# Per-phase semaphore lifetime helper and the hidden-layer handshake of the tail, in a two-layer cross-attention kernel

A Trainium2 kernel in raw Bass, reviewed for correctness before it was run.

## The reference

~~~python
import numpy as np
import jax
import jax.numpy as jnp
def _softmax(x, axis=-1):
    return jax.nn.softmax(x, axis=axis)
def _gelu(x):
    return jax.nn.gelu(x, approximate=True)
def _silu(x):
    return jax.nn.silu(x)
def _sigmoid(x):
    return jax.nn.sigmoid(x)
def _layernorm(x, axis=-1, eps=1e-05):
    m = jnp.mean(x, axis=axis, keepdims=True)
    v = jnp.var(x, axis=axis, keepdims=True)
    return (x - m) / jnp.sqrt(v + eps)
def _scatter_add(tgt, idx, src, axis=0):
    return tgt.at[idx].add(src)
def _segment_sum(src, seg, n):
    return jax.ops.segment_sum(src, seg, n)
kernel_name = 'mk_xattn_seq_d2_seqx_r2_90470f'
def setup_inputs(seed: int=0):
    np.random.seed(seed)
    _w = jnp.asarray
    def _rec_inputs():
        import jax
        import jax.numpy as jnp
        _rk = jax.random.key(seed)
        x = -0.0003929 + 0.9999 * jax.random.normal(jax.random.fold_in(_rk, 1), (1, 4096, 512), jnp.float32)
        _lenS = 4096 - jax.random.randint(jax.random.fold_in(_rk, 7), (1,), 0, max(1, 4096 // 4) + 1, jnp.int32)
        _lenS2 = 3202 - jax.random.randint(jax.random.fold_in(_rk, 8), (1,), 0, max(1, 3202 // 4) + 1, jnp.int32)
        _ctx_1024P = jax.random.normal(jax.random.fold_in(_rk, 11), (1, 16, 512), jnp.float32)
        _ctx_1024c = jax.random.dirichlet(jax.random.fold_in(_rk, 511), 0.3 * jnp.ones((16,), jnp.float32), (1, 3202))
        _ctx_1024t = jnp.einsum('bsk,bkd->bsd', _ctx_1024c, _ctx_1024P)
        _ctx_1024t = _ctx_1024t * jax.lax.rsqrt(jnp.mean(jnp.square(_ctx_1024t)) + 1e-12) * 0.953939
        ctx_1024 = 2.81802e-05 + 1.00001 * (_ctx_1024t + 0.3 * jax.random.normal(jax.random.fold_in(_rk, 611), (1, 3202, 512), jnp.float32))
        return (x, ctx_1024)
    x, ctx_1024 = _rec_inputs()
    def _L0_xattn_setup():
        import jax, jax.numpy as jnp
        import numpy as np
        B, L, D = (32, 256, 512)
        H, DK, DV = (8, 16, 16)
        def _xavier(key, shape):
            fan_in, fan_out = (shape[0], shape[1])
            std = (2.0 / (fan_in + fan_out)) ** 0.5
            return std * jax.random.normal(key, shape, dtype=jnp.float32)
        key = jax.random.key(seed)
        ks = jax.random.split(key, 11)
        return {'Q': jax.random.normal(ks[0], (B, L, D), jnp.float32), 'K': jax.random.normal(ks[1], (B, L, D), jnp.float32), 'V': jax.random.normal(ks[2], (B, L, D), jnp.float32), 'W_q': _xavier(ks[3], (D, H * DK)), 'W_k': _xavier(ks[4], (D, H * DK)), 'W_v': _xavier(ks[5], (D, H * DV)), 'W_o': _xavier(ks[6], (H * DV, D)), 'w1': _xavier(ks[7], (D, D)), 'b1': jnp.zeros((D,), jnp.float32), 'w2': _xavier(ks[8], (D, D)), 'b2': jnp.zeros((D,), jnp.float32)}
    _L0_xattn_all = _L0_xattn_setup()
    _L0_xattn_in = {k: v for k, v in _L0_xattn_all.items() if k in ('W_q', 'W_k', 'W_v', 'W_o', 'w1', 'b1', 'w2', 'b2')}
    del _L0_xattn_all
    def _L1_xattn_setup():
        import jax, jax.numpy as jnp
        import numpy as np
        D = 512
        H = 16
        HD = D // H
        DFF = 4 * D
        LN_EPS = 1e-05
        def layernorm(x, gamma, beta):
            mu = jnp.mean(x, axis=-1, keepdims=True)
            var = jnp.mean(jnp.square(x - mu), axis=-1, keepdims=True)
            return (x - mu) * jax.lax.rsqrt(var + LN_EPS) * gamma + beta
        key = jax.random.key(seed)
        ks = jax.random.split(key, 10)
        B, Nq, Nk = (2, 1024, 1024)
        s = 0.02
        return {'q_x': jax.random.normal(ks[0], (B, Nq, D), jnp.float32), 'kv_x': jax.random.normal(ks[1], (B, Nk, D), jnp.float32), 'Wq': jax.random.normal(ks[2], (D, D), jnp.float32) * s, 'Wkv': jax.random.normal(ks[3], (2 * D, D), jnp.float32) * s, 'Wo': jax.random.normal(ks[4], (D, D), jnp.float32) * s, 'bo': jnp.zeros((D,), jnp.float32), 'ln_q_g': jnp.ones((D,), jnp.float32), 'ln_q_b': jnp.zeros((D,), jnp.float32), 'ln_kv_g': jnp.ones((D,), jnp.float32), 'ln_kv_b': jnp.zeros((D,), jnp.float32), 'W1': jax.random.normal(ks[5], (DFF, D), jnp.float32) * s, 'b1': jnp.zeros((DFF,), jnp.float32), 'W2': jax.random.normal(ks[6], (D, DFF), jnp.float32) * s, 'b2': jnp.zeros((D,), jnp.float32)}
    _L1_xattn_all = _L1_xattn_setup()
    _L1_xattn_in = {k: v for k, v in _L1_xattn_all.items() if k in ('Wq', 'Wkv', 'Wo', 'bo', 'ln_q_g', 'ln_q_b', 'ln_kv_g', 'ln_kv_b', 'W1', 'b1', 'W2', 'b2')}
    del _L1_xattn_all
    return {'x': x, 'ctx_1024': ctx_1024, 'L0_xattn_W_q': _L0_xattn_in['W_q'], 'L0_xattn_W_k': _L0_xattn_in['W_k'], 'L0_xattn_W_v': _L0_xattn_in['W_v'], 'L0_xattn_W_o': _L0_xattn_in['W_o'], 'L0_xattn_w1': _L0_xattn_in['w1'], 'L0_xattn_b1': _L0_xattn_in['b1'], 'L0_xattn_w2': _L0_xattn_in['w2'], 'L0_xattn_b2': _L0_xattn_in['b2'], 'L1_xattn_Wq': _L1_xattn_in['Wq'], 'L1_xattn_Wkv': _L1_xattn_in['Wkv'], 'L1_xattn_Wo': _L1_xattn_in['Wo'], 'L1_xattn_bo': _L1_xattn_in['bo'], 'L1_xattn_ln_q_g': _L1_xattn_in['ln_q_g'], 'L1_xattn_ln_q_b': _L1_xattn_in['ln_q_b'], 'L1_xattn_ln_kv_g': _L1_xattn_in['ln_kv_g'], 'L1_xattn_ln_kv_b': _L1_xattn_in['ln_kv_b'], 'L1_xattn_W1': _L1_xattn_in['W1'], 'L1_xattn_b1': _L1_xattn_in['b1'], 'L1_xattn_W2': _L1_xattn_in['W2'], 'L1_xattn_b2': _L1_xattn_in['b2']}
def reference(x, ctx_1024, L0_xattn_W_q, L0_xattn_W_k, L0_xattn_W_v, L0_xattn_W_o, L0_xattn_w1, L0_xattn_b1, L0_xattn_w2, L0_xattn_b2, L1_xattn_Wq, L1_xattn_Wkv, L1_xattn_Wo, L1_xattn_bo, L1_xattn_ln_q_g, L1_xattn_ln_q_b, L1_xattn_ln_kv_g, L1_xattn_ln_kv_b, L1_xattn_W1, L1_xattn_b1, L1_xattn_W2, L1_xattn_b2):
    import jax
    import jax.numpy as jnp
    def _L0_xattn_ref(Q, K, V, W_q, W_k, W_v, W_o, w1, b1, w2, b2):
        import jax, jax.numpy as jnp
        import numpy as np
        B, L, D = (32, 256, 512)
        H, DK, DV = (8, 16, 16)
        def _xavier(key, shape):
            fan_in, fan_out = (shape[0], shape[1])
            std = (2.0 / (fan_in + fan_out)) ** 0.5
            return std * jax.random.normal(key, shape, dtype=jnp.float32)
        b, lq, _ = Q.shape
        lk = K.shape[1]
        Qh = (Q @ W_q).reshape(b, lq, H, DK)
        Kh = (K @ W_k).reshape(b, lk, H, DK)
        Vh = (V @ W_v).reshape(b, lk, H, DV)
        scale = 1.0 / jnp.sqrt(jnp.float32(DK))
        scores = jnp.einsum('bqhd,bkhd->bhqk', Qh, Kh) * scale
        attn = jax.nn.softmax(scores, axis=-1)
        ctx = jnp.einsum('bhqk,bkhd->bqhd', attn, Vh).reshape(b, lq, H * DV)
        attn_out = ctx @ W_o
        X = Q + attn_out
        h = jax.nn.relu(X @ w1.T + b1)
        ffn_out = h @ w2.T + b2
        return ffn_out + X
    def _L1_xattn_ref(q_x, kv_x, Wq, Wkv, Wo, bo, ln_q_g, ln_q_b, ln_kv_g, ln_kv_b, W1, b1, W2, b2):
        import jax, jax.numpy as jnp
        import numpy as np
        D = 512
        H = 16
        HD = D // H
        DFF = 4 * D
        LN_EPS = 1e-05
        def layernorm(x, gamma, beta):
            mu = jnp.mean(x, axis=-1, keepdims=True)
            var = jnp.mean(jnp.square(x - mu), axis=-1, keepdims=True)
            return (x - mu) * jax.lax.rsqrt(var + LN_EPS) * gamma + beta
        B, Nq, _ = q_x.shape
        Nk = kv_x.shape[1]
        scale = HD ** (-0.5)
        q = layernorm(q_x, ln_q_g, ln_q_b) @ Wq.T
        kv = layernorm(kv_x, ln_kv_g, ln_kv_b) @ Wkv.T
        q = q.reshape(B, Nq, H, HD).transpose(0, 2, 1, 3)
        kv = kv.reshape(B, Nk, 2, H, HD).transpose(2, 0, 3, 1, 4)
        k, v = (kv[0], kv[1])
        attn = jnp.einsum('bhqd,bhkd->bhqk', q, k) * scale
        attn = jax.nn.softmax(attn, axis=-1)
        out = jnp.einsum('bhqk,bhkd->bhqd', attn, v)
        out = out.transpose(0, 2, 1, 3).reshape(B, Nq, D)
        x = q_x + out @ Wo.T + bo
        h = jax.nn.silu(x @ W1.T + b1)
        x = x + h @ W2.T + b2
        return x
    x = _L0_xattn_ref(x, ctx_1024, ctx_1024, L0_xattn_W_q, L0_xattn_W_k, L0_xattn_W_v, L0_xattn_W_o, L0_xattn_w1, L0_xattn_b1, L0_xattn_w2, L0_xattn_b2)
    x = _L1_xattn_ref(x, ctx_1024, L1_xattn_Wq, L1_xattn_Wkv, L1_xattn_Wo, L1_xattn_bo, L1_xattn_ln_q_g, L1_xattn_ln_q_b, L1_xattn_ln_kv_g, L1_xattn_ln_kv_b, L1_xattn_W1, L1_xattn_b1, L1_xattn_W2, L1_xattn_b2)
    return x
_drawn_inputs = setup_inputs
def setup_inputs(seed=0):
    import zlib
    import numpy as np
    out = dict(_drawn_inputs(seed))
    spreads = {'L0_xattn_b1': (0.0, 0.1),
     'L0_xattn_b2': (0.0, 0.1),
     'L1_xattn_bo': (0.0, 0.1),
     'L1_xattn_ln_q_g': (1.0, 0.6),
     'L1_xattn_ln_q_b': (0.0, 0.8),
     'L1_xattn_ln_kv_g': (1.0, 0.6),
     'L1_xattn_ln_kv_b': (0.0, 0.532),
     'L1_xattn_b1': (0.0, 0.1),
     'L1_xattn_b2': (0.0, 0.1)}
    factors = {'L1_xattn_Wq': 8.0}
    for name, (base, spread) in spreads.items():
        noise = np.random.default_rng([zlib.crc32(name.encode()), seed]).standard_normal(out[name].shape)
        drawn = base * np.exp(spread * noise) if base else spread * noise
        out[name] = jnp.asarray(drawn.astype(out[name].dtype))
    for name, factor in factors.items():
        out[name] = (out[name] * factor).astype(out[name].dtype)
    return out
~~~

## The kernel before

This version deadlocked:

~~~text
DeadlockException: Deadlock detected!
simulate(): machine quiescent with 33 timeline(s) still parked — deadlock:
  core 0 I-11399: parked on SemWait { wait: SyncWait { sync_type: semaphore, id: 197, ant_name: Some("t0_dve_steps"), wait_mode: sem_ge_reg, wait_value: None, wait_reg: Some("SP_tmp_11396") }, receive_overhead_ns: 0 }
  core 0 I-11476: parked on SemWait { wait: SyncWait { sync_type: semaphore, id: 199, ant_name: Some("t0_y_done"), wait_mode: sem_ge_reg, wait_value: None, wait_reg: Some("DVE_tmp_11441") }, receive_overhead_ns: 7 }
  core 0 I-11477: parked on DeviceAcquire { device: Engine { engine: DVE, component: WAIT_STAGE }, role: OTHER, parts: DeviceParts { mask: 65535, mode: 0 } }
  core 0 I-11478: parked on DeviceAcquire { device: Engine { engine: DVE, component: WAIT_STAGE }, role: OTHER, parts: DeviceParts { mask: 65535, mode: 0 } }
  core 0 I-11479: parked on DeviceAcquire { device: Engine { engine: DVE, component: WAIT_STAGE }, role: OTHER, parts: DeviceParts { mask: 65535, mode: 0 } }
  core 0 I-11480: parked on DeviceAcquire { device: Engine { engine: DVE, component: WAIT_STAGE }, role: OTHER, parts: DeviceParts { mask: 65535, mode: 0 } }
  core 0 I-11495: parked on SemWait { wait: SyncWait { sync_type: semaphore, id: 200, ant_name: Some("t0_hp_done0"), wait_mode: sem_ge_reg, wait_value: None, wait_reg: Some("Activation_tmp_11492") }, receive_overhead_ns: 4 }
[cut]
~~~

~~~python
from contextlib import ExitStack
import concourse.bass as bass
from concourse import mybir
F32 = mybir.dt.float32
F32R = mybir.dt.float32r
ALU = mybir.AluOpType
ACT = mybir.ActivationFunctionType
AX = mybir.AxisListType
P = 128
D = 512
KT = D // P
T = 4096
NB = 512
S = 3202
ST = -(-S // P)
SPAD = ST * P
LN_EPS = 1e-5
def f32(ap):
    return ap.bitcast(F32)
class Step:
    def __init__(self, sem, base=0):
        self.sem, self.base, self.k = sem, base, 0
    def inc(self, ins):
        self.k += 1
        ins.then_inc(self.sem, 1)
        return self.k
def split_weights(nc, ctx, name, jobs):
    PIECE = 2048
    pieces = []
    for src, hi, lo in jobs:
        for c in range(0, src.shape[1], PIECE):
            e = min(c + PIECE, src.shape[1])
            pieces.append((src[:, c:e], hi[:, c:e], lo[:, c:e], e - c))
    with ExitStack() as inner:
        stage = inner.enter_context(nc.sbuf_tensor(f"{name}_stage", [P, 2, PIECE], F32))
        loaded = [ctx.enter_context(nc.semaphore(f"{name}_loaded{i}")) for i in range(2)]
        hi_done = ctx.enter_context(nc.semaphore(f"{name}_hi_done"))
        lo_done = ctx.enter_context(nc.semaphore(f"{name}_lo_done"))
        block = inner.enter_context(nc.Block())
        @block.sync
        def _(sp):
            for i, (src, _, _, w) in enumerate(pieces):
                if i >= 2:
                    sp.wait_ge(lo_done, i - 1)
                sp.dma_start(stage[:, i % 2, 0:w], src).then_inc(loaded[i % 2], 16)
        @block.scalar
        def _(act):
            for i, (_, hi, _, w) in enumerate(pieces):
                act.wait_ge(loaded[i % 2], 16 * (i // 2 + 1))
                act.activation(hi, stage[:, i % 2, 0:w], ACT.Copy).then_inc(hi_done, 1)
        @block.vector
        def _(dve):
            for i, (_, hi, lo, w) in enumerate(pieces):
                dve.wait_ge(loaded[i % 2], 16 * (i // 2 + 1))
                dve.wait_ge(hi_done, i + 1)
                dve.tensor_tensor(lo, stage[:, i % 2, 0:w], f32(hi), ALU.subtract).then_inc(lo_done, 1)
def rows(w, width):
    return [w[k * P:(k + 1) * P, 0:width] for k in range(w.shape[0] // P)]
def weight(nc, ctx, name, kt, width):
    hi = ctx.enter_context(nc.sbuf_tensor(f"{name}_hi", [P, kt, width], F32R))
    lo = ctx.enter_context(nc.sbuf_tensor(f"{name}_lo", [P, kt, width], F32R))
    return hi, lo
def weight_jobs(w, dram):
    return [(src, w[0][:, k, :], w[1][:, k, :]) for k, src in enumerate(rows(dram, dram.shape[1]))]
def project(nc, name, x, tokens, weights, outs, ln=None):
    RING = 4
    full, rest = divmod(tokens, NB)
    rest_pad = -(-rest // P) * P
    use_raw = any(o[0] == "raw" for o in outs)
    def products(width):
        found = []
        for src, wname, kind, dst in outs:
            if kind == "rows":
                found += [(src, wname, kind, dst, m) for m in range(dst.shape[1] // P)]
            else:
                found += [(src, wname, kind, dst, t) for t in range(width // P)]
        return found
    R = len(products(NB))
    uses = [len(range(s, R, RING)) for s in range(RING)]
    with ExitStack() as ctx:
        def sb(n, shape, dt):
            return ctx.enter_context(nc.sbuf_tensor(f"{name}_{n}", shape, dt))
        def ps(n, shape):
            return ctx.enter_context(nc.psum_tensor(f"{name}_{n}", shape, F32))
        def sem(n):
            return ctx.enter_context(nc.semaphore(f"{name}_{n}"))
        W = {n: weight(nc, ctx, f"{name}_{n}", KT, w.shape[1]) for n, w in weights.items()}
        split_weights(nc, ctx, name, [j for n, w in weights.items() for j in weight_jobs(W[n], w)])
        xt = sb("xt", [P, KT, NB], F32)
        xh, xl = sb("xh", [P, KT, NB], F32R), sb("xl", [P, KT, NB], F32R)
        xc = sb("xc", [P, KT, NB], F32)
        sq = sb("sq", [P, KT, NB], F32)
        zh, zl = sb("zh", [P, KT, NB], F32R), sb("zl", [P, KT, NB], F32R)
        sqh, sql = sb("sqh", [P, KT, NB], F32R), sb("sql", [P, KT, NB], F32R)
        std, rstd = sb("std", [P, NB], F32), sb("rstd", [P, NB], F32)
        gb = sb("gb", [P, 2, KT], F32)
        eps = sb("eps", [P, 1], F32)
        inv_d = sb("inv_d", [P, P], F32)
        inv_dr = sb("inv_dr", [P, P], F32R)
        out = [sb(f"out{i}", [P, 1024], F32R) for i in range(RING)]
        prod = [ps(f"prod{i}", [P, NB]) for i in range(RING)]
        mean, var = ps("mean", [P, NB]), ps("var", [P, NB])
        x_loaded, const_loaded, consts_done = sem("x_loaded"), sem("const_loaded"), sem("consts_done")
        dve_steps, act_steps, stats_done = sem("dve_steps"), sem("act_steps"), sem("stats_done")
        prod_done = [sem(f"prod_done{i}") for i in range(RING)]
        hi_done = [sem(f"hi_done{i}") for i in range(RING)]
        lo_done = [sem(f"lo_done{i}") for i in range(RING)]
        stored = [sem(f"stored{i}") for i in range(RING)]
        NDVE = 2 if ln is None else 12
        NACT = 3
        def blocks(eng, body):
            with eng.Fori(0, full) as n:
                body(n, NB, NB)
            if rest:
                body(full, rest, rest_pad)
        def source(which):
            return (xh, xl) if which == "raw" else (zh, zl)
        def halves(s, kind, dst, wp):
            if kind == "rows":
                return out[s][:, 0:wp], out[s][:, NB:NB + wp], prod[s][:, 0:wp]
            H, hd = dst.shape[0], dst.shape[3] // 2
            o = out[s][:, 0:H * 2 * hd].rearrange("p (h d) -> p h d", h=H)
            return o[:, :, 0:hd], o[:, :, hd:2 * hd], prod[s][:, 0:H * hd].rearrange("p (h d) -> p h d", h=H)
        def products_read(eng, n):
            last = (R - 1) % RING
            eng.wait_ge(prod_done[last], n * uses[last])
        block = ctx.enter_context(nc.Block())
        @block.sync
        def _(sp):
            if ln is not None:
                sp.dma_start(gb[:, 0, :], ln[0][:, :]).then_inc(const_loaded, 16)
                sp.dma_start(gb[:, 1, :], ln[1][:, :]).then_inc(const_loaded, 16)
            def body(n, w, wp):
                sp.wait_ge(dve_steps, n * NDVE)
                sp.dma_start(xt[:, :, 0:w], x.rearrange("(k p) t -> p k t", p=P)[:, :, bass.ds(n * NB, w)]).then_inc(x_loaded, 16)
                for i, (src, wn, kind, dst, m) in enumerate(products(wp)):
                    s = i % RING
                    sp.wait_ge(lo_done[s], n * uses[s] + i // RING + 1)
                    if kind == "rows":
                        to = dst[:, m * P:(m + 1) * P, bass.ds(n * NB, wp)].rearrange("s p c -> p s c")
                        of = f32(out[s][:, 0:2 * NB]).rearrange("p (s c) -> p s c", s=2)[:, :, 0:wp]
                    else:
                        H, hd2 = dst.shape[0], dst.shape[3]
                        to = dst[:, :, bass.ds(n * (NB // P) + m, 1), :].rearrange("h p t d -> p h (t d)")
                        of = f32(out[s][:, 0:H * hd2]).rearrange("p (h d) -> p h d", h=H)
                    sp.dma_start(to, of).then_inc(stored[s], 16)
            blocks(sp, body)
            tail = products(rest_pad) if rest else []
            for s in range(RING):
                count = full * uses[s] + len(range(s, len(tail), RING))
                if count:
                    sp.wait_ge(stored[s], 16 * count)
        @block.scalar
        def _(act):
            if ln is not None:
                act.wait_ge(consts_done, 3)
            def body(n, w, wp):
                if ln is not None:
                    act.wait_ge(dve_steps, n * NDVE + 3)
                    act.wait_ge(stats_done, n * 2)
                    act.activation(sq[:, :, 0:w], xc[:, :, 0:w], ACT.Square).then_inc(act_steps, 1)
                    act.wait_ge(act_steps, n * NACT + 1)
                    act.activation(sqh[:, :, 0:w], sq[:, :, 0:w], ACT.Copy).then_inc(act_steps, 1)
                    act.wait_ge(stats_done, n * 2 + 2)
                    act.activation(std[:, 0:w], var[:, 0:w], ACT.Sqrt, bias=eps[:, 0:1]).then_inc(act_steps, 1)
                for i, (src, wn, kind, dst, m) in enumerate(products(wp)):
                    s = i % RING
                    act.wait_ge(prod_done[s], n * uses[s] + i // RING + 1)
                    act.wait_ge(stored[s], (n * uses[s] + i // RING) * 16)
                    hi, _, y = halves(s, kind, dst, wp)
                    act.activation(hi, y, ACT.Copy).then_inc(hi_done[s], 1)
            blocks(act, body)
        @block.vector
        def _(dve):
            if ln is not None:
                dve.memset(eps[:], LN_EPS).then_inc(consts_done, 1)
                dve.memset(inv_d[:], 1.0 / D).then_inc(consts_done, 1)
                dve.wait_ge(consts_done, 2)
                dve.tensor_copy(inv_dr[:], inv_d[:]).then_inc(consts_done, 1)
                dve.wait_ge(const_loaded, 32)
            def body(n, w, wp):
                step = Step(dve_steps, n * NDVE)
                def chain(ins):
                    step.inc(ins)
                    dve.wait_ge(dve_steps, n * NDVE + step.k)
                if wp > w:
                    for t in (xh, xl) + ((zh, zl) if ln is not None else ()):
                        products_read(dve, n)
                        dve.memset(f32(t[:, :, w:wp]), 0.0)
                dve.wait_ge(x_loaded, n * 16 + 16)
                products_read(dve, n)
                chain(dve.tensor_copy(xh[:, :, 0:w], xt[:, :, 0:w]))
                chain(dve.tensor_tensor(xl[:, :, 0:w], xt[:, :, 0:w], f32(xh[:, :, 0:w]), ALU.subtract))
                if ln is not None:
                    wide = [P, KT, w]
                    dve.wait_ge(stats_done, n * 2 + 1)
                    chain(dve.tensor_tensor(xc[:, :, 0:w], xt[:, :, 0:w],
                                            mean[:, 0:w].unsqueeze(1).to_broadcast(wide), ALU.subtract))
                    dve.wait_ge(act_steps, n * NACT + 2)
                    chain(dve.tensor_tensor(sql[:, :, 0:w], sq[:, :, 0:w], f32(sqh[:, :, 0:w]), ALU.subtract))
                    dve.wait_ge(act_steps, n * NACT + 3)
                    chain(dve.reciprocal(rstd[:, 0:w], std[:, 0:w]))
                    chain(dve.tensor_tensor(sq[:, :, 0:w], xc[:, :, 0:w],
                                            rstd[:, 0:w].unsqueeze(1).to_broadcast(wide), ALU.mult))
                    for k in range(KT):
                        last = dve.tensor_scalar(xc[:, k, 0:w], sq[:, k, 0:w], gb[:, 0, k:k + 1], gb[:, 1, k:k + 1],
                                                 ALU.mult, ALU.add)
                        step.inc(last)
                    dve.wait_ge(dve_steps, n * NDVE + step.k)
                    chain(dve.tensor_copy(zh[:, :, 0:w], xc[:, :, 0:w]))
                    chain(dve.tensor_tensor(zl[:, :, 0:w], xc[:, :, 0:w], f32(zh[:, :, 0:w]), ALU.subtract))
                assert step.k == NDVE
                for i, (src, wn, kind, dst, m) in enumerate(products(wp)):
                    s = i % RING
                    dve.wait_ge(hi_done[s], n * uses[s] + i // RING + 1)
                    hi, lo, y = halves(s, kind, dst, wp)
                    dve.tensor_tensor(lo, y, f32(hi), ALU.subtract).then_inc(lo_done[s], 1)
            blocks(dve, body)
        @block.tensor
        def _(pe):
            if ln is not None:
                pe.wait_ge(consts_done, 3)
            def body(n, w, wp):
                pe.wait_ge(dve_steps, n * NDVE + 2)
                if ln is not None:
                    for stat, (h, l), need in ((mean, (xh, xl), 2), (var, (sqh, sql), 4)):
                        pe.wait_ge(dve_steps, n * NDVE + need)
                        for i in range(2 * KT):
                            mm = pe.matmul(stat[:, 0:w], inv_dr[:], (h, l)[i // KT][:, i % KT, 0:w],
                                           start=(i == 0), stop=(i == 2 * KT - 1))
                        mm.then_inc(stats_done, 1)
                    pe.wait_ge(dve_steps, n * NDVE + 12)
                for i, (src, wn, kind, dst, m) in enumerate(products(wp)):
                    s = i % RING
                    pe.wait_ge(lo_done[s], n * uses[s] + i // RING)
                    xs, ws = source(src), W[wn]
                    terms = [(k, a, b) for k in range(KT) for a, b in ((0, 0), (0, 1), (1, 0))]
                    for j, (k, a, b) in enumerate(terms):
                        if kind == "rows":
                            o, l, r = prod[s][:, 0:wp], ws[a][:, k, m * P:(m + 1) * P], xs[b][:, k, 0:wp]
                        else:
                            c = ws[a].shape[2]
                            o, l, r = prod[s][:, 0:c], xs[b][:, k, m * P:(m + 1) * P], ws[a][:, k, :]
                        mm = pe.matmul(o, l, r, start=(j == 0), stop=(j == len(terms) - 1))
                    mm.then_inc(prod_done[s], 1)
            blocks(pe, body)
GROUPS = ST // 2
RINGS = [0, 1, 2, 3] * (GROUPS // 4) + [4]
LAG = 3
CHUNKS = 3
CHUNK = -(-S // CHUNKS) // 2 * 2 + 2 * (-(-S // CHUNKS) % 2)
UNITS = (NB // P) * CHUNKS
UNITS_AT = {1: [0], 2: [1], 3: [2], 4: [3], 5: [4, 5], 6: [6], 7: [7], 8: [8], 9: [9], 10: [10, 11]}
ROW_AT = 12
POOL_LO = (1, 4, 7, 10)
DVE_HI = (3, 9)
QB = T // NB
class Item:
    def __init__(self, pair, k, qb, j, half, prev_k=None, next_k=None, first=False, last=False, final_head=False):
        self.final_head = final_head
        self.pair, self.k, self.qb, self.j = pair, k, qb, j
        self.h = pair * 2 + k
        self.n = self.h * QB + qb
        self.use = self.h * (QB // 2) + half
        self.prev_use = self.use if j == 1 else self.use - 1
        self.next_use = self.use if j == 0 else self.use + 1
        self.prev_k = k if prev_k is None else prev_k
        self.next_k = k if next_k is None else next_k
        self.starts_head, self.ends_head = prev_k is not None, next_k is not None
        self.first, self.last = first, last
def attention(nc, name, H, hd, q, k, v, acc_out):
    SCALE = float(hd) ** -0.5
    ROW = -(-3 * hd // 32) * 32
    C = ROW + 1
    M = 96
    PAIRS = H // 2
    LAST_KEYS = S - (ST - 1) * P
    with ExitStack() as ctx:
        def sb(n, shape, dt):
            return ctx.enter_context(nc.sbuf_tensor(f"{name}_{n}", shape, dt))
        def ps(n, shape):
            return ctx.enter_context(nc.psum_tensor(f"{name}_{n}", shape, F32))
        def sem(n):
            return ctx.enter_context(nc.semaphore(f"{name}_{n}"))
        kt = [sb(f"k{i}", [C, SPAD], F32R) for i in range(2)]
        vt = [sb(f"v{i}", [P, ST, M], F32R) for i in range(2)]
        qt = [sb(f"q{i}", [C, NB], F32R) for i in range(2)]
        prob = [sb(f"prob{i}", [P, 2 * NB], F32) for i in range(5)]
        phi = [sb(f"phi{i}", [P, 2 * NB], F32R) for i in range(5)]
        plo = [sb(f"plo{i}", [P, 2 * NB], F32R) for i in range(5)]
        acc_sb = [sb(f"acc_sb{i}", [M, NB], F32) for i in range(2)]
        maxes = sb("maxes", [P, NB // P, CHUNKS], F32)
        negmax = sb("negmax", [P, NB // P], F32)
        ident = sb("ident", [P, P], F32)
        score = [ps(f"score{i}", [P, 2 * NB]) for i in range(2)]
        mscore = ps("mscore", [P, 3 * NB])
        acc = ps("acc", [M, NB])
        k_loaded = [sem(f"k_loaded{i}") for i in range(2)]
        v_loaded = [sem(f"v_loaded{i}") for i in range(2)]
        q_loaded = [sem(f"q_loaded{i}") for i in range(2)]
        filled, ident_done = sem("filled"), sem("ident_done")
        score_done = [sem(f"score_done{i}") for i in range(2)]
        exp_done = [sem(f"exp_done{i}") for i in range(5)]
        hi_done = [sem(f"hi_done{i}") for i in range(5)]
        lo_done = [sem(f"lo_done{i}") for i in range(5)]
        pv_done = [sem(f"pv_done{i}") for i in range(5)]
        unit_done, unit_read = sem("unit_done"), sem("unit_read")
        neg_done, row_done, row_copied = sem("neg_done"), sem("row_done"), sem("row_copied")
        acc_copied = sem("acc_copied")
        acc_stored = [sem(f"acc_stored{i}") for i in range(2)]
        def items(eng):
            def pair(p, first, last):
                for kk in range(2):
                    yield Item(p, kk, 0, 0, 0, prev_k=1 - kk, first=first and kk == 0,
                               final_head=last and kk == 1)
                    with eng.Fori(0, QB // 2 - 1) as i:
                        yield Item(p, kk, i * 2 + 1, 1, i)
                        yield Item(p, kk, i * 2 + 2, 0, i + 1)
                    yield Item(p, kk, QB - 1, 1, QB // 2 - 1, next_k=1 - kk, last=last and kk == 1)
            yield from pair(0, True, False)
            with eng.Fori(1, PAIRS - 1) as p:
                yield from pair(p, False, False)
            yield from pair(PAIRS - 1, False, True)
        def steps(it):
            return range(GROUPS + LAG) if it.last else range(GROUPS)
        def ring_uses(it, g):
            return it.n * RINGS.count(RINGS[g]) + RINGS[:g].count(RINGS[g])
        def score_buffer(j, use, g):
            x = j * GROUPS + g
            return x % 2, use * GROUPS + x // 2
        def lagged(it, s, lag):
            g = s - lag
            if g >= GROUPS or (g < 0 and it.first):
                return None
            if g >= 0:
                return g, RINGS[g], ring_uses(it, g), it.k
            g += GROUPS
            r = RINGS[g]
            return g, r, it.n * RINGS.count(r) - RINGS[g:].count(r), it.prev_k
        FILLS, REFILLS = [], []
        for i in range(2):
            FILLS.append((f32(vt[i][:]), 1.0))
            REFILLS.append((f32(vt[i][:, ST - 1, 2 * hd:M]), 0.0))
            FILLS += [(f32(kt[i][ROW:C, 0:S]), 1.0), (f32(kt[i][ROW:C, S:SPAD]), 0.0)]
            if ROW > 3 * hd:
                FILLS += [(f32(kt[i][ROW - 32:ROW, :]), 0.0), (f32(qt[i][ROW - 32:ROW, :]), 0.0)]
        TOP = [(f32(vt[i][0:LAST_KEYS, ST - 1, 2 * hd:M]), 1.0) for i in range(2)]
        NFILL = len(FILLS) + len(REFILLS) + len(TOP)
        block = ctx.enter_context(nc.Block())
        @block.sync
        def _(sp):
            def load_kv(h, kk):
                rows = bass.ds(h * hd, hd)
                for at, half in ((0, 0), (hd, 1), (2 * hd, 0)):
                    sp.dma_start(f32(kt[kk][at:at + hd, :]), k[half, rows, :]).then_inc(k_loaded[kk], 16)
                sp.dma_start(f32(vt[kk][:, :, 0:2 * hd]),
                             v[bass.ds(h, 1)].rearrange("o p t d -> p (o t) d")).then_inc(v_loaded[kk], 16)
            def load_q(h, qb, j):
                rows, cols = bass.ds(h * hd, hd), bass.ds(qb * NB, NB)
                for at, half in ((0, 0), (hd, 0), (2 * hd, 1)):
                    sp.dma_start(f32(qt[j][at:at + hd, :]), q[half, rows, cols]).then_inc(q_loaded[j], 16)
            def store(h, qb, j, n):
                sp.wait_ge(acc_copied, n + 1)
                sp.dma_start(acc_out[bass.ds(h, 1), :, bass.ds(qb * NB, NB)].rearrange("o r c -> (o r) c"),
                             acc_sb[j][0:3 * hd, :]).then_inc(acc_stored[j], 16)
            sp.wait_ge(filled, NFILL)
            load_kv(0, 0)
            load_q(0, 0, 0)
            for it in items(sp):
                if not it.last:
                    if not it.first:
                        b, before = score_buffer(1 - it.j, it.prev_use, GROUPS - 1)
                        sp.wait_ge(score_done[b], before + 1)
                    if it.ends_head:
                        load_q(it.h + 1, 0, 1 - it.j)
                    else:
                        load_q(it.h, it.qb + 1, 1 - it.j)
                if not it.first:
                    if it.starts_head:
                        store(it.h - 1, QB - 1, 1 - it.j, it.n - 1)
                    else:
                        store(it.h, it.qb - 1, 1 - it.j, it.n - 1)
                if it.starts_head and not it.final_head:
                    if not it.first:
                        sp.wait_ge(pv_done[4], it.h * QB)
                    load_kv(it.h + 1, 1 - it.k)
                if it.last:
                    store(it.h, it.qb, it.j, it.n)
            for j in range(2):
                sp.wait_ge(acc_stored[j], H * (QB // 2) * 16)
        @block.gpsimd
        def _(pool):
            pool.memset(ident[:], 0.0).then_inc(ident_done, 1)
            pool.wait_ge(ident_done, 1)
            pool.affine_select(out=ident[:], in_=ident[:], compare_op=ALU.not_equal, fill=1.0, base=0,
                               pattern=[[-1, P]], channel_multiplier=1).then_inc(ident_done, 1)
            for it in items(pool):
                for s in steps(it):
                    if (x := lagged(it, s, 2)) and x[0] in POOL_LO:
                        _, r, uses, _ = x
                        pool.wait_ge(hi_done[r], uses + 1)
                        pool.tensor_tensor(plo[r][:], prob[r][:], f32(phi[r][:]), ALU.subtract).then_inc(lo_done[r], 1)
        @block.scalar
        def _(act):
            def copy_row(j, n):
                act.wait_ge(row_done, n + 1)
                act.activation(qt[j][ROW:C, :], mscore[0:1, 0:NB], ACT.Copy).then_inc(row_copied, 1)
            def copy_acc(n, j, use):
                act.wait_ge(pv_done[4], n + 1)
                act.wait_ge(acc_stored[j], use * 16)
                act.activation(acc_sb[j][0:3 * hd, :], acc[0:3 * hd, :], ACT.Copy).then_inc(acc_copied, 1)
            copy_row(0, 0)
            for it in items(act):
                for s in steps(it):
                    if s < GROUPS:
                        b, before = score_buffer(it.j, it.use, s)
                        r = RINGS[s]
                        act.wait_ge(score_done[b], before + 1)
                        act.wait_ge(pv_done[r], ring_uses(it, s))
                        act.activation(prob[r][:], score[b][:], ACT.Exp, scale=SCALE).then_inc(exp_done[r], 1)
                    if s == ROW_AT and not it.last:
                        copy_row(1 - it.j, it.n + 1)
                    if (x := lagged(it, s, 1)) and x[0] not in DVE_HI:
                        _, r, uses, _ = x
                        act.wait_ge(exp_done[r], uses + 1)
                        act.activation(phi[r][:], prob[r][:], ACT.Copy).then_inc(hi_done[r], 1)
                    if s == LAG - 1 and not it.first:
                        copy_acc(it.n - 1, 1 - it.j, it.prev_use)
                    if s == GROUPS + LAG - 1:
                        copy_acc(it.n, it.j, it.use)
        @block.vector
        def _(dve):
            def maximum(n, u):
                t, c = divmod(u, CHUNKS)
                w = min(CHUNK, S - c * CHUNK)
                dve.wait_ge(unit_done, n * UNITS + u + 1)
                dve.tensor_reduce(maxes[:, t, c:c + 1], mscore[:, 0:w], AX.X, ALU.max).then_inc(unit_read, 1)
                if u == UNITS - 1:
                    dve.wait_ge(unit_read, n * UNITS + UNITS)
                    dve.tensor_reduce(negmax[:], maxes[:], AX.X, ALU.max, negate=True).then_inc(neg_done, 1)
            for ap, value in FILLS:
                dve.memset(ap, value).then_inc(filled, 1)
            dve.wait_ge(filled, len(FILLS))
            for ap, value in REFILLS:
                dve.memset(ap, value).then_inc(filled, 1)
            dve.wait_ge(filled, len(FILLS) + len(REFILLS))
            for ap, value in TOP:
                dve.memset(ap, value).then_inc(filled, 1)
            for u in range(UNITS):
                maximum(0, u)
            for it in items(dve):
                for s in steps(it):
                    if not it.last:
                        for u in UNITS_AT.get(s, ()):
                            maximum(it.n + 1, u)
                    if (x := lagged(it, s, 1)) and x[0] in DVE_HI:
                        _, r, uses, _ = x
                        dve.wait_ge(exp_done[r], uses + 1)
                        dve.tensor_copy(phi[r][:], prob[r][:]).then_inc(hi_done[r], 1)
                    if (x := lagged(it, s, 2)) and x[0] not in POOL_LO:
                        _, r, uses, _ = x
                        dve.wait_ge(hi_done[r], uses + 1)
                        dve.tensor_tensor(plo[r][:], prob[r][:], f32(phi[r][:]), ALU.subtract).then_inc(lo_done[r], 1)
        @block.tensor
        def _(pe):
            def unit(n, j, kk, u):
                t, c = divmod(u, CHUNKS)
                lo, hi = c * CHUNK, min((c + 1) * CHUNK, S)
                pe.wait_ge(unit_read, n * UNITS + u)
                for at in range(lo, hi, NB):
                    e = min(at + NB, hi)
                    mm = pe.matmul(mscore[:, at - lo:e - lo], qt[j][0:3 * hd, t * P:(t + 1) * P],
                                   kt[kk][0:3 * hd, at:e], start=True, stop=True)
                mm.then_inc(unit_done, 1)
            def make_row(n):
                pe.wait_ge(neg_done, n + 1)
                for t in range(NB // P):
                    mm = pe.matmul(mscore[0:1, t * P:(t + 1) * P], negmax[:, t:t + 1], ident[:], start=True, stop=True)
                mm.then_inc(row_done, 1)
            pe.wait_ge(ident_done, 2)
            pe.wait_ge(k_loaded[0], 48)
            pe.wait_ge(q_loaded[0], 48)
            for u in range(UNITS):
                unit(0, 0, 0, u)
            make_row(0)
            for it in items(pe):
                for s in steps(it):
                    if s < GROUPS:
                        if s == 0:
                            pe.wait_ge(row_copied, it.n + 1)
                        if x := lagged(it, s, 2):
                            pe.wait_ge(exp_done[x[1]], x[2] + 1)
                        b, _ = score_buffer(it.j, it.use, s)
                        for i in range(2):
                            t = 2 * s + i
                            mm = pe.matmul(score[b][:, i * NB:(i + 1) * NB], kt[it.k][:, t * P:(t + 1) * P],
                                           qt[it.j][:], start=True, stop=True)
                        mm.then_inc(score_done[b], 1)
                    if not it.last:
                        if s == 1:
                            pe.wait_ge(q_loaded[1 - it.j], (it.next_use + 1) * 48)
                            if it.ends_head:
                                pe.wait_ge(k_loaded[it.next_k], (it.pair + it.k + 1) * 48)
                        for u in UNITS_AT.get(s, ()):
                            unit(it.n + 1, 1 - it.j, it.next_k, u)
                        if s == ROW_AT:
                            make_row(it.n + 1)
                    if x := lagged(it, s, LAG):
                        g, r, uses, kk = x
                        if g == 0:
                            if it.starts_head:
                                pe.wait_ge(v_loaded[it.k], (it.pair + 1) * 16)
                            pe.wait_ge(acc_copied, it.n)
                        pe.wait_ge(hi_done[r], uses + 1)
                        pe.wait_ge(lo_done[r], uses + 1)
                        for i in range(2):
                            for part in (phi, plo):
                                t = 2 * g + i
                                mm = pe.matmul(acc[:], vt[kk][:, t, :], part[r][:, i * NB:(i + 1) * NB],
                                               start=(t == 0 and part is phi), stop=(t == ST - 1 and part is plo))
                        mm.then_inc(pv_done[r], 1)
def tail(nc, name, H, hd, acc, x, wo, bo, w1, b1, func, w2, b2, out):
    KO = H * hd // P
    HT = P // hd
    F = w1.shape[1]
    FT = F // P
    with ExitStack() as ctx:
        def sb(n, shape, dt):
            return ctx.enter_context(nc.sbuf_tensor(f"{name}_{n}", shape, dt))
        def ps(n, shape):
            return ctx.enter_context(nc.psum_tensor(f"{name}_{n}", shape, F32))
        def sem(n):
            return ctx.enter_context(nc.semaphore(f"{name}_{n}"))
        WO, W1, W2 = weight(nc, ctx, f"{name}_wo", KO, D), weight(nc, ctx, f"{name}_w1", KT, F), weight(nc, ctx, f"{name}_w2", FT, D)
        split_weights(nc, ctx, name, weight_jobs(WO, wo) + weight_jobs(W1, w1) + weight_jobs(W2, w2))
        bias1 = sb("bias1", [P, FT], F32)
        bias2 = sb("bias2", [P, KT], F32)
        biaso = sb("biaso", [P, KT], F32)
        part = sb("part", [P, 3, KO, NB], F32)
        X = sb("X", [P, KT, NB], F32)
        y = sb("y", [P, KT, NB], F32) if KO < KT else part[:, 1]
        xh, xl = sb("xh", [P, KT, NB], F32R), sb("xl", [P, KT, NB], F32R)
        h = [sb(f"h{i}", [P, NB], F32) for i in range(2)]
        hh = [sb(f"hh{i}", [P, NB], F32R) for i in range(2)]
        hl = [sb(f"hl{i}", [P, NB], F32R) for i in range(2)]
        hp = [ps(f"hp{i}", [P, NB]) for i in range(2)]
        yp = [ps(f"yp{m}", [P, NB]) for m in range(KT)]
        const_loaded, loaded, stored = sem("const_loaded"), sem("acts_loaded"), sem("stored")
        dve_steps = sem("dve_steps")
        wo_done, y_done = sem("wo_done"), sem("y_done")
        hp_done = [sem(f"hp_done{i}") for i in range(2)]
        act_done = [sem(f"act_done{i}") for i in range(2)]
        hh_done = [sem(f"hh_done{i}") for i in range(2)]
        hl_done = [sem(f"hl_done{i}") for i in range(2)]
        used = [sem(f"used{i}") for i in range(2)]
        NCONST = 48 if bo is not None else 32
        NLOAD = 3 * H + 1
        O_LO, X_DONE, X_LO, NDVE = 5, 5 + KT, 7 + KT, 7 + 2 * KT
        HALF = FT // 2
        block = ctx.enter_context(nc.Block())
        @block.sync
        def _(sp):
            sp.dma_start(bias1[:], b1[:, :]).then_inc(const_loaded, 16)
            sp.dma_start(bias2[:], b2[:, :]).then_inc(const_loaded, 16)
            if bo is not None:
                sp.dma_start(biaso[:], bo[:, :]).then_inc(const_loaded, 16)
            with sp.Fori(0, T // NB) as n:
                cols = bass.ds(n * NB, NB)
                sp.wait_ge(dve_steps, n * NDVE)
                sp.wait_ge(stored, n * 16)
                for i in range(3):
                    for hx in range(H):
                        at = hx % HT * hd
                        sp.dma_start(part[at:at + hd, i, hx // HT, :], acc[hx, i * hd:(i + 1) * hd, cols]).then_inc(loaded, 16)
                sp.dma_start(X[:], x.rearrange("(k p) t -> p k t", p=P)[:, :, cols]).then_inc(loaded, 16)
                sp.wait_ge(dve_steps, n * NDVE + NDVE)
                sp.dma_start(out.rearrange("(k p) t -> p k t", p=P)[:, :, cols], y[:]).then_inc(stored, 16)
            sp.wait_ge(stored, T // NB * 16)
        @block.vector
        def _(dve):
            dve.wait_ge(const_loaded, NCONST)
            with dve.Fori(0, T // NB) as n:
                base = n * NDVE
                step = Step(dve_steps)
                def chain(ins):
                    step.inc(ins)
                    dve.wait_ge(dve_steps, base + step.k)
                dve.wait_ge(loaded, n * (NLOAD * 16) + NLOAD * 16)
                chain(dve.tensor_tensor(part[:, 0], part[:, 0], part[:, 1], ALU.add))
                chain(dve.reciprocal(part[:, 2], part[:, 2]))
                chain(dve.tensor_tensor(part[:, 0], part[:, 0], part[:, 2], ALU.mult))
                dve.wait_ge(hp_done[1], n * HALF)
                chain(dve.tensor_copy(xh[:, 0:KO], part[:, 0]))
                chain(dve.tensor_tensor(xl[:, 0:KO], part[:, 0], f32(xh[:, 0:KO]), ALU.subtract))
                dve.wait_ge(wo_done, n + 1)
                for m in range(KT):
                    if bo is not None:
                        step.inc(dve.scalar_tensor_tensor(X[:, m], yp[m][:], biaso[:, m:m + 1], X[:, m], ALU.add, ALU.add))
                    else:
                        step.inc(dve.tensor_tensor(X[:, m], yp[m][:], X[:, m], ALU.add))
                dve.wait_ge(dve_steps, base + step.k)
                chain(dve.tensor_copy(xh[:], X[:]))
                chain(dve.tensor_tensor(xl[:], X[:], f32(xh[:]), ALU.subtract))
                for m in range(FT):
                    b, before = m % 2, n * HALF + m // 2
                    dve.wait_ge(hh_done[b], before + 1)
                    dve.wait_ge(used[b], before)
                    dve.tensor_tensor(hl[b][:], h[b][:], f32(hh[b][:]), ALU.subtract).then_inc(hl_done[b], 1)
                dve.wait_ge(y_done, n + 1)
                for m in range(KT):
                    step.inc(dve.scalar_tensor_tensor(y[:, m], yp[m][:], bias2[:, m:m + 1], X[:, m], ALU.add, ALU.add))
                assert step.k == NDVE
        @block.scalar
        def _(act):
            act.wait_ge(const_loaded, NCONST)
            with act.Fori(0, T // NB) as n:
                for m in range(FT):
                    b, before = m % 2, n * HALF + m // 2
                    act.wait_ge(hp_done[b], before + 1)
                    act.wait_ge(hl_done[b], before)
                    act.activation(h[b][:], hp[b][:], func, bias=bias1[:, m:m + 1]).then_inc(act_done[b], 1)
                    act.wait_ge(act_done[b], before + 1)
                    act.wait_ge(used[b], before)
                    act.activation(hh[b][:], h[b][:], ACT.Copy).then_inc(hh_done[b], 1)
        @block.tensor
        def _(pe):
            TERMS = ((0, 0), (0, 1), (1, 0))
            def use_hidden(n, m):
                b, before = m % 2, n * HALF + m // 2
                pe.wait_ge(hl_done[b], before + 1)
                for a, c in TERMS:
                    for d in range(KT):
                        mm = pe.matmul(yp[d][:], W2[a][:, m, d * P:(d + 1) * P], (hh, hl)[c][b][:],
                                       start=(m == 0 and (a, c) == (0, 0)), stop=(m == FT - 1 and (a, c) == (1, 0)))
                mm.then_inc(used[b], 1)
            with pe.Fori(0, T // NB) as n:
                pe.wait_ge(dve_steps, n * NDVE + O_LO)
                for d in range(KT):
                    for i, (k, a, c) in enumerate([(k, a, c) for k in range(KO) for a, c in TERMS]):
                        mm = pe.matmul(yp[d][:], WO[a][:, k, d * P:(d + 1) * P], (xh, xl)[c][:, k],
                                       start=(i == 0), stop=(i == 3 * KO - 1))
                mm.then_inc(wo_done, 1)
                pe.wait_ge(dve_steps, n * NDVE + X_LO)
                for m in range(FT):
                    b, before = m % 2, n * HALF + m // 2
                    pe.wait_ge(act_done[b], before)
                    for i, (k, a, c) in enumerate([(k, a, c) for k in range(KT) for a, c in TERMS]):
                        mm = pe.matmul(hp[b][:], W1[a][:, k, m * P:(m + 1) * P], (xh, xl)[c][:, k],
                                       start=(i == 0), stop=(i == 3 * KT - 1))
                    mm.then_inc(hp_done[b], 1)
                    if m:
                        use_hidden(n, m - 1)
                use_hidden(n, FT - 1)
def build(nc, a, out):
    L0, L1 = (8, 16), (16, 32)
    def scratch(n, shape):
        return nc.dram_tensor(n, shape, F32).ap()
    q, k, v, acc = [], [], [], []
    for i, (H, hd) in enumerate((L0, L1)):
        q.append(scratch(f"q{i}", [2, H * hd, T]))
        k.append(scratch(f"k{i}", [2, H * hd, SPAD]))
        v.append(scratch(f"v{i}", [H, P, ST, 2 * hd]))
        acc.append(scratch(f"acc{i}", [H, 3 * hd, T]))
    x1 = scratch("x1", [D, T])
    ctx_t, x = a["ctx_1024"], a["x"]
    project(nc, "kv", ctx_t, S,
            {"k0": a["L0_xattn_W_k"], "v0": a["L0_xattn_W_v"], "k1": a["L1_xattn_Wkv"][:, 0:D], "v1": a["L1_xattn_Wkv"][:, D:2 * D]},
            [("raw", "k0", "rows", k[0]), ("raw", "v0", "heads", v[0]),
             ("ln", "k1", "rows", k[1]), ("ln", "v1", "heads", v[1])],
            ln=(a["L1_xattn_ln_kv_g"], a["L1_xattn_ln_kv_b"]))
    project(nc, "pq0", x, T, {"q0": a["L0_xattn_W_q"]}, [("raw", "q0", "rows", q[0])])
    attention(nc, "a0", *L0, q[0], k[0], v[0], acc[0])
    tail(nc, "t0", *L0, acc[0], x, a["L0_xattn_W_o"], None, a["L0_xattn_w1"], a["L0_xattn_b1"], ACT.Relu,
         a["L0_xattn_w2"], a["L0_xattn_b2"], x1)
    project(nc, "pq1", x1, T, {"q1": a["L1_xattn_Wq"]}, [("ln", "q1", "rows", q[1])],
            ln=(a["L1_xattn_ln_q_g"], a["L1_xattn_ln_q_b"]))
    attention(nc, "a1", *L1, q[1], k[1], v[1], acc[1])
    tail(nc, "t1", *L1, acc[1], x1, a["L1_xattn_Wo"], a["L1_xattn_bo"], a["L1_xattn_W1"], a["L1_xattn_b1"], ACT.Silu,
         a["L1_xattn_W2"], a["L1_xattn_b2"], out)
TRANSPOSED = {"x", "ctx_1024", "L0_xattn_w1", "L0_xattn_w2", "L1_xattn_Wq", "L1_xattn_Wkv", "L1_xattn_Wo",
              "L1_xattn_W1", "L1_xattn_W2"}
def kernel(**inputs):
    import numpy as np
    import concourse.bacc as bacc
    from concourse.bass_utils import run_bass_kernel_spmd
    nc = bacc.Bacc("TRN2", target_bir_lowering=False, num_devices=1)
    arrays, aps = {}, {}
    for name, value in inputs.items():
        a = np.asarray(value)
        if name in ("x", "ctx_1024"):
            a = a[0]
        if a.ndim == 1:
            a = a.reshape(-1, P)
        if name in TRANSPOSED or value.ndim == 1:
            a = a.T
        a = np.ascontiguousarray(a)
        arrays[f"in_{name}"] = a
        aps[name] = nc.dram_tensor(f"in_{name}", a.shape, mybir.dt.from_np(a.dtype), kind="ExternalInput").ap()
    out = nc.dram_tensor("out_t", (D, T), F32, kind="ExternalOutput").ap()
    build(nc, aps, out)
    r = run_bass_kernel_spmd(nc, [arrays], core_ids=[0])
    return np.ascontiguousarray(r.results[0]["out_t"].T)[None]
~~~

## The change

The kernel runs two cross-attention layers as seven sequential phases, with fp32 operands split into high and low fp32r parts. The change gives every phase one helper that hands out SBUF, PSUM and semaphores, then clears and frees the phase's semaphores and places a barrier before the next phase. In the tail, the vector engine now learns that the second FFN matmul has finished from `used[1]`, which the tensor engine already increments. A separate semaphore and a redundant wait of the sync engine are dropped.

~~~diff
--- before.py
+++ after.py
@@ -1,5 +1,5 @@
-from contextlib import ExitStack
+from contextlib import ExitStack, contextmanager
 import concourse.bass as bass
 from concourse import mybir
 F32 = mybir.dt.float32
 F32R = mybir.dt.float32r
@@ -16,27 +16,40 @@
 SPAD = ST * P
 LN_EPS = 1e-5
 def f32(ap):
     return ap.bitcast(F32)
+@contextmanager
+def phase(nc, name):
+    with ExitStack() as ctx:
+        sems = []
+        def sb(n, shape, dt):
+            return ctx.enter_context(nc.sbuf_tensor(f"{name}_{n}", shape, dt))
+        def ps(n, shape):
+            return ctx.enter_context(nc.psum_tensor(f"{name}_{n}", shape, F32))
+        def sem(n):
+            sems.append(nc.alloc_semaphore(f"{name}_{n}"))
+            return sems[-1]
+        yield ctx, sb, ps, sem
+    nc.clear_and_free_semaphores(sems)
+    nc.all_engine_barrier()
 class Step:
     def __init__(self, sem, base=0):
         self.sem, self.base, self.k = sem, base, 0
     def inc(self, ins):
         self.k += 1
         ins.then_inc(self.sem, 1)
         return self.k
-def split_weights(nc, ctx, name, jobs):
+def split_weights(nc, sem, name, jobs):
     PIECE = 2048
     pieces = []
     for src, hi, lo in jobs:
         for c in range(0, src.shape[1], PIECE):
             e = min(c + PIECE, src.shape[1])
             pieces.append((src[:, c:e], hi[:, c:e], lo[:, c:e], e - c))
     with ExitStack() as inner:
         stage = inner.enter_context(nc.sbuf_tensor(f"{name}_stage", [P, 2, PIECE], F32))
-        loaded = [ctx.enter_context(nc.semaphore(f"{name}_loaded{i}")) for i in range(2)]
-        hi_done = ctx.enter_context(nc.semaphore(f"{name}_hi_done"))
-        lo_done = ctx.enter_context(nc.semaphore(f"{name}_lo_done"))
+        loaded = [sem(f"w_loaded{i}") for i in range(2)]
+        hi_done, lo_done = sem("w_hi_done"), sem("w_lo_done")
         block = inner.enter_context(nc.Block())
         @block.sync
         def _(sp):
             for i, (src, _, _, w) in enumerate(pieces):
@@ -76,17 +89,11 @@
                 found += [(src, wname, kind, dst, t) for t in range(width // P)]
         return found
     R = len(products(NB))
     uses = [len(range(s, R, RING)) for s in range(RING)]
-    with ExitStack() as ctx:
-        def sb(n, shape, dt):
-            return ctx.enter_context(nc.sbuf_tensor(f"{name}_{n}", shape, dt))
-        def ps(n, shape):
-            return ctx.enter_context(nc.psum_tensor(f"{name}_{n}", shape, F32))
-        def sem(n):
-            return ctx.enter_context(nc.semaphore(f"{name}_{n}"))
+    with phase(nc, name) as (ctx, sb, ps, sem):
         W = {n: weight(nc, ctx, f"{name}_{n}", KT, w.shape[1]) for n, w in weights.items()}
-        split_weights(nc, ctx, name, [j for n, w in weights.items() for j in weight_jobs(W[n], w)])
+        split_weights(nc, sem, name, [j for n, w in weights.items() for j in weight_jobs(W[n], w)])
         xt = sb("xt", [P, KT, NB], F32)
         xh, xl = sb("xh", [P, KT, NB], F32R), sb("xl", [P, KT, NB], F32R)
         xc = sb("xc", [P, KT, NB], F32)
         sq = sb("sq", [P, KT, NB], F32)
@@ -274,15 +281,9 @@
     C = ROW + 1
     M = 96
     PAIRS = H // 2
     LAST_KEYS = S - (ST - 1) * P
-    with ExitStack() as ctx:
-        def sb(n, shape, dt):
-            return ctx.enter_context(nc.sbuf_tensor(f"{name}_{n}", shape, dt))
-        def ps(n, shape):
-            return ctx.enter_context(nc.psum_tensor(f"{name}_{n}", shape, F32))
-        def sem(n):
-            return ctx.enter_context(nc.semaphore(f"{name}_{n}"))
+    with phase(nc, name) as (ctx, sb, ps, sem):
         kt = [sb(f"k{i}", [C, SPAD], F32R) for i in range(2)]
         vt = [sb(f"v{i}", [P, ST, M], F32R) for i in range(2)]
         qt = [sb(f"q{i}", [C, NB], F32R) for i in range(2)]
         prob = [sb(f"prob{i}", [P, 2 * NB], F32) for i in range(5)]
@@ -523,17 +524,11 @@
     KO = H * hd // P
     HT = P // hd
     F = w1.shape[1]
     FT = F // P
-    with ExitStack() as ctx:
-        def sb(n, shape, dt):
-            return ctx.enter_context(nc.sbuf_tensor(f"{name}_{n}", shape, dt))
-        def ps(n, shape):
-            return ctx.enter_context(nc.psum_tensor(f"{name}_{n}", shape, F32))
-        def sem(n):
-            return ctx.enter_context(nc.semaphore(f"{name}_{n}"))
+    with phase(nc, name) as (ctx, sb, ps, sem):
         WO, W1, W2 = weight(nc, ctx, f"{name}_wo", KO, D), weight(nc, ctx, f"{name}_w1", KT, F), weight(nc, ctx, f"{name}_w2", FT, D)
-        split_weights(nc, ctx, name, weight_jobs(WO, wo) + weight_jobs(W1, w1) + weight_jobs(W2, w2))
+        split_weights(nc, sem, name, weight_jobs(WO, wo) + weight_jobs(W1, w1) + weight_jobs(W2, w2))
         bias1 = sb("bias1", [P, FT], F32)
         bias2 = sb("bias2", [P, KT], F32)
         biaso = sb("biaso", [P, KT], F32)
         part = sb("part", [P, 3, KO, NB], F32)
@@ -546,9 +541,9 @@
         hp = [ps(f"hp{i}", [P, NB]) for i in range(2)]
         yp = [ps(f"yp{m}", [P, NB]) for m in range(KT)]
         const_loaded, loaded, stored = sem("const_loaded"), sem("acts_loaded"), sem("stored")
         dve_steps = sem("dve_steps")
-        wo_done, y_done = sem("wo_done"), sem("y_done")
+        wo_done = sem("wo_done")
         hp_done = [sem(f"hp_done{i}") for i in range(2)]
         act_done = [sem(f"act_done{i}") for i in range(2)]
         hh_done = [sem(f"hh_done{i}") for i in range(2)]
         hl_done = [sem(f"hl_done{i}") for i in range(2)]
@@ -565,9 +560,8 @@
             if bo is not None:
                 sp.dma_start(biaso[:], bo[:, :]).then_inc(const_loaded, 16)
             with sp.Fori(0, T // NB) as n:
                 cols = bass.ds(n * NB, NB)
-                sp.wait_ge(dve_steps, n * NDVE)
                 sp.wait_ge(stored, n * 16)
                 for i in range(3):
                     for hx in range(H):
                         at = hx % HT * hd
@@ -605,9 +599,9 @@
                     b, before = m % 2, n * HALF + m // 2
                     dve.wait_ge(hh_done[b], before + 1)
                     dve.wait_ge(used[b], before)
                     dve.tensor_tensor(hl[b][:], h[b][:], f32(hh[b][:]), ALU.subtract).then_inc(hl_done[b], 1)
-                dve.wait_ge(y_done, n + 1)
+                dve.wait_ge(used[1], n * HALF + HALF)
                 for m in range(KT):
                     step.inc(dve.scalar_tensor_tensor(y[:, m], yp[m][:], bias2[:, m:m + 1], X[:, m], ALU.add, ALU.add))
                 assert step.k == NDVE
         @block.scalar
~~~

## The check

The check is the build for the chip, then a run in the instruction-level simulator with its race detector on. The run must end, and the outputs must be finite and agree with the reference within bounds. The ways it can end:

A. it passes
B. a data race: two accesses to the same memory (SBUF, PSUM or DRAM) that nothing orders, a PSUM bank conflict among them
C. a semaphore race: a wait that different increments can meet, or an increment or clear that is not ordered with a wait and can change what the wait sees
D. deadlock or hang: instructions wait on each other for ever, whether the build finds the cycle, the simulator stops, or the run times out
E. NaN or inf turns up in an output or on the way
F. wrong values: finite, but they differ from the reference by more than the check allows
G. a read of memory that was never written or still holds another tile's data, or an access out of bounds
H. the build refuses the kernel: no space, an operand or instruction that the hardware rules do not allow, or a check of the builder such as low-precision accumulation
I. the chip stops the program with an error

## The review, before the run

**Old deadlock.** `y_done` had a wait but no increment. The replacement is `dve.wait_ge(used[1], n * HALF + HALF)`. FT is 4 in t0 and 16 in t1, both even, so the last `use_hidden(n, FT - 1)` has b = 1. It raises `used[1]` to exactly (n+1)*HALF. PE matmuls complete in program order, so all four `yp` banks are final. PE reaches that point without needing anything from DVE after `hl_done`, so there is no new cycle.

**Tail counts.** `dve_steps` per trip is 3 (add, reciprocal, multiply) + 2 (xh, xl) + 4 (X) + 2 (xh, xl) + 4 (y) = 15 = NDVE. O_LO = 5 and X_LO = 11 match. `loaded` gains (3H+1)*16 per trip and is waited at the full total. No later load can be in flight then.

**Removed SP wait.** Trip n-1 ends with `sp.wait_ge(dve_steps, n * NDVE + NDVE)`, which is the same value, so X and `part` are free. In t1 `y` aliases `part[:, 1]`; `sp.wait_ge(stored, n * 16)` still protects it from the reload.

**Tail buffers.**
- `yp`: PE rewrites it after `dve_steps` n*15+5, beyond DVE's last read in the prior trip. W2 accumulation starts after X_LO, past the X adds.
- `hp[b]`: guarded by `act_done[b] >= before`.
- `h[b]`: ACT waits `hl_done[b] >= before`.
- `hh[b]`, `hl[b]`: both writers wait `used[b] >= before`; PE waits `hl_done`, which follows `hh_done`.
- `xh`/`xl`: DVE waits `wo_done` inside a trip and `hp_done[1] >= n*HALF` across trips.
- PSUM: four `yp` and two `hp` tensors, one bank each. Every `start=True` therefore clears only its own bank.

**Semaphore recycling.** This deserves the least trust. The phases take 26, 26, 38, 19, 26, 38 and 19 semaphores, 192 in all. The old trace put `t0_dve_steps`, the 98th taken, at id 197, so the 256 ids would not last without reuse. The Block is entered on `ctx`, so it closes before `clear_and_free_semaphores(sems)`, and a barrier follows the clear.

The clear needs the Block's exit to join all engines. The code already relies on that: in `project`, `xt` takes the bytes of the released stage, and SP's first load into it in the next Block waits for no semaphore of the split. The earlier run passed through three phases that way without a race report.

Every DMA count is also consumed before its phase ends:
- `stored`, `acc_stored`: SP's closing waits.
- `x_loaded`, `loaded`, `const_loaded`: DVE, plus ACT for the tail constants.
- `q_loaded`, `k_loaded`, `v_loaded`: PE, up to the last head.
- `w_loaded`: ACT and DVE.

The last `used[0]` increment has no direct waiter, but PE's later `used[1]` increment follows it.

**Phases not yet reached.** pq1 is `project` with ln, no remainder, R = 4 and one use per ring. Twelve DVE steps match NDVE. `products_read` protects zh/zl, and `stats_done` protects sqh/sql. a1 differs from a0 in H = 16, hd = 32, ROW = 96 and C = 97; start partition 96 is legal and all 97 qt rows are written. PSUM is 4+3+1 = 8 banks. Handshakes scale with `it.n` and `it.h`.

**Space.** t1 needs 144 KiB of weights, 24 part, 8 X, 16 xh/xl and 12 for h/hh/hl: about 204 KiB, below the roughly 208 KiB usable per the Trainium skill's SBUF page. These allocations are unchanged and already built.

**Values.** Padded keys have zero K and V and zero ones-columns, so their exp(0) = 1 adds nothing. Rounding `negmax` to fp32r shifts all keys of a query equally and cancels. Three-term products keep near-fp32 accuracy. Weight transposes, bias reshapes and head-to-partition maps match the reference. Silu's accuracy in t1 is untested so far.

Chances: A 0.78, B 0.05, C 0.05, D 0.03, E 0.01, F 0.04, G 0.01, H 0.02, I 0.01.

Forecast: A

## The result

The version passed the check.

## Why

**The handshake that was broken.** In the tail's vector program the waiter `dve.wait_ge(y_done, n + 1)` stood before the four final `y` adds. No increment of `y_done` stood anywhere in the earlier code. The trace names it: I-11476 parked on `t0_y_done`, a sync wait on `t0_dve_steps` and a scalar wait on `t0_hp_done0`.

The sync engine could not get the last four steps of that trip. The tensor engine could not pass `pe.wait_ge(dve_steps, n * NDVE + O_LO)` for the next trip. So no `hp_done[0]` followed for the scalar engine.

**Why the replacement holds.** `use_hidden` raises `used[1]` for odd m. FT is 4 in t0 and 16 in t1, so the last call, m = FT - 1, is odd. It raises `used[1]` to `n * HALF + HALF`, the value that DVE now waits for. The increment sits on the last matmul of that call, and matmuls complete in program order, so all four `yp` banks are final.

DVE's earlier wait, `dve.wait_ge(used[b], before)` at m = FT - 1, reaches only `n * HALF + HALF - 1`. Had the new line used that count, or `used[0]`, DVE could have read `yp` while the last W2 terms were accumulating (not run).

**The dropped sync wait.** The preceding trip ends with `sp.wait_ge(dve_steps, n * NDVE + NDVE)`. With that trip's n one smaller, the value equals the removed `n * NDVE`; in the first trip the removed wait asked for zero. The other wait had to stay: in t1 KO = KT = 4, so `y` is `part[:, 1]`, and only `sp.wait_ge(stored, n * 16)` holds the reload back until the store has read it.

**Semaphore recycling.** By count, `t0_dve_steps` is the 98th semaphore taken, and the trace gives it id 197. If ids are handed out upward, the first was 100 and 156 are available. The earlier version took 194 and still reached the simulator, so some ids were presumably used again there too, first in a1.

A recycled id that kept an old count would let early waits pass (not run). In `phase`, the Block is on `ctx` and closes first. `nc.clear_and_free_semaphores(sems)` then runs, and `nc.all_engine_barrier()` keeps any engine from touching a recycled id before the clear. Every DMA semaphore has been waited to its last count inside its phase, so no transfer can increment one after the clear.

**What the runs decide.** The earlier run stopped in t0, so it says nothing of how pq1, a1 and t1 execute. The passing run covers them: their ring counts, a1's use of 8 PSUM banks, and the accuracy of Silu within the check's bounds, which the review had left open.

**Not settled.** No run separates the parts of the change. Replacing `y_done` removes the deadlock seen. Whether the clear and the barrier were needed too depends on what `nc.semaphore` did on release, which is not shown. That a Block's exit joins all engines is supported by the pass but not shown in the code. The margin to the error bounds is unknown.

## On a chip

The run was in the simulator only, so activation accuracy on silicon is open: the Trainium skill's ScalarE page gives measured errors of up to 165 ULP for exp, and nothing shown says how near the bounds the outputs lie. Whether the clear-and-barrier sequence behaves the same on a chip rests on nothing shown.

## The review in hindsight

The forecast was right. The deciding step was counting `used[1]` with the real FT of both tails: both are even, so the last `use_hidden` raises `used[1]` to exactly the awaited value. Matching the removed sync wait against the end of the preceding trip closed the second risk, and noting the `y` alias in t1 showed which wait had to stay.

The review rightly put the least trust in semaphore recycling and checked that every DMA count is consumed before the clear.

One list there is incomplete. It says that "The last `used[0]` increment has no direct waiter" and names no other such increment. The last increments of `pv_done[0]` to `pv_done[3]` in each attention phase, and the last two of `w_lo_done` in each weight split, have none either. They are covered by the same kind of argument: a later increment from the same engine is waited for (`pv_done[4]`, or later DVE increments). The review did not spell this out.

It also used id 197 only to show that reuse is needed. It did not observe that the earlier version had reached the simulator with 194 semaphores, which suggests that ids were already being reused there.

## What to carry to other kernels

When a wait has no increment anywhere and an existing semaphore is to replace it, check that its last increment of the trip sits on the final producer, that the producer reaches it without needing anything the waiter does after the wait, and that the count is right for every shape the code serves; here that needed FT to be even. Before a wait is dropped as redundant, find the line that already establishes the same value, and look for aliases that the remaining waits must still protect. When semaphore ids are used again, check that every engine has finished its waits and increments on them before the clear, that each DMA count is waited out in full before it, and that a barrier stands between the clear and the next user.
